# A change to a kernel

A Trainium2 kernel in raw Bass. Each change is traced through the code before it is run; then its result is given, and at the end why.

## The inputs

From the reference program:

~~~python
kernel_name = 'mk_cond_resid_d2_seqx_r2_135c8f'
~~~

The reference program's inputs, by name, type and shape:

~~~text
x: float32 [64, 128, 2048]
itok_B_0_15: int32 [64]
itok_B_78_3631: int32 [64]
L0_cond_weights: float32 [16, 128, 128]
L1_cond_log_dt: float32 [128]
L1_cond_C: float32 [128, 64, 2]
L1_cond_log_A_real: float32 [128, 64]
L1_cond_A_imag: float32 [128, 64]
L1_cond_D: float32 [128]
~~~

## The kernel

This version passes the check below. Parts that the changes do not touch are left out, as marked.

~~~python
import math
from contextlib import ExitStack
import concourse.bass as bass
from concourse import mybir
F32 = mybir.dt.float32
F16 = mybir.dt.float16
I32 = mybir.dt.int32
U8 = mybir.dt.uint8
ALU = mybir.AluOpType
ACT = mybir.ActivationFunctionType
P = 128
NB, H, T = 64, 128, 2048
NC = 16
NM = 64
Q = 256
NJ = T // Q
JJ = 2
NG = NJ // JJ
ROWS = JJ * NB
HT = H // 2
NS = 9
US = 8.0
KS = 256.0
ROUND = 1.5 * 2.0 ** 23
TWO_PI_HI = 6.28125
TWO_PI_LO = 2 * math.pi - TWO_PI_HI
LN2_HI = 0.693359375
LN2_LO = math.log(2.0) - LN2_HI
KROW = 3 * P
MUL, ADD, SUB = ALU.mult, ALU.add, ALU.subtract
TAPS = 30
PIECES = 5
BRIDGE = 9
RUNUP = 20
LENGTHS = 8
WAVES = 5
TURNED = 3
TH = 2
XS = 6
STAGES = 4
KEPT, HELD, BOTH = 10, 4, 1
KEPT_PLACES = (8, 9, 4, 5, 6, 7, 0, 1, 2, 3)
SPLIT_FROM = NB - KEPT - HELD
HELD_FROM, BOTH_FROM = NB - HELD, NB - BOTH
RING = 6
EARLY = 16
PAIRS = H // 2
UN = 4
PEELED = 3
LOOPS = (PAIRS - 4 - PEELED + 1) // UN
def ap(t, offset, dims, parts=P, first=0):
    width = 1
    for n in t.shape[1:]:
        width *= n
    return bass.AP(t, offset + first * width, [[width, parts]] + [list(d) for d in dims])
def build(nc, x, cond, length, w_in, log_dt, c_in, log_a, a_im, d_in, out):
    u_dram = nc.dram_tensor("u_scratch", [H, ROWS, NG, Q], F32, kind="Internal")
    k_dram = nc.dram_tensor("k_scratch", [H, 2, KROW], F16, kind="Internal")
    ctx = ExitStack()
    with ctx:
        def sb(name, shape, dt, where=ctx):
            return where.enter_context(nc.sbuf_tensor(name, shape, dt))
        def sem(name):
            return ctx.enter_context(nc.semaphore(name))
        cond_sb = sb("cond_sb", [1, NB], I32)
        len_i = sb("len_i", [P, 1], I32)
        len_f = sb("len_f", [P, NG + 1], F32)
        row_i = sb("row_i", [P, 1], I32)
        row_f = sb("row_f", [P, 1], F32)
        pad = sb("pad", [P, 8], F32)
        d_col = sb("d_col", [P, 1], F32)
        act_in = sb("act_in", [P, 1], F32)
        ident = sb("ident", [P, P], F32)
        eyes = sb("eyes", [P, 2, NM], F16)
        parts = sb("parts", [P, TH, 2, 2, P], F16)
        lam_v = sb("lam_v", [P, H, 2, 2], F16)
        mask_i = sb("mask_i", [P, Q], I32)
        mask = sb("mask", [P, NG, Q], U8)
        a_re, a_imt = (sb(f"alpha_{n}", [P, H, 16], F32) for n in ("re", "im"))
        b_re, b_imt = (sb(f"beta_{n}", [P, H, 16], F32) for n in ("re", "im"))
        mixing = ExitStack()
        w_f = sb("w_f", [P, NC, H], F32, mixing)
        x_f = [sb(f"x_f{i}", [P, T], F32, mixing) for i in range(XS - 2)]
        w_buf = [sb(f"w_buf{i}", [P, H], F32, mixing) for i in range(XS)]
        x_f += [sb(f"x_f{i}", [P, T], F32, mixing) for i in range(XS - 2, XS)]
        stage = [sb(f"stage{i}", [P, JJ, NG, Q], F32, mixing) for i in range(STAGES)]
        mixing.close()
        rows = ExitStack()
        u_row = [sb(f"u_row{i}", [P, 2, NG, Q], F32, rows) for i in range(3)]
        u_t = [sb(f"u_t{i}", [P, 2, 2, 2, NG * ROWS], F16, rows) for i in range(2)]
        sb("rows_pad", [P, (XS - 2) * T + (XS + NC) * H - (3 * 2 * NG * Q + 2 * 4 * NG * ROWS)], F32, rows)
        u_row += [sb("u_row3", [P, 2, NG, Q], F32, rows)]
        u_t += [sb("u_t2", [P, 2, 2, 2, NG * ROWS], F16, rows)]
        kept = [sb(f"kept{i}", [P, NG, Q], F32, rows) for i in range(KEPT)]
        rows.close()
# ... lines 96 to 108 left out
        tables = ExitStack()
        st_sb = [sb(f"st_sb{i}", [P, 2, 2, NG * ROWS], F16, tables) for i in range(2)]
        g_x = [sb(f"g_x{i}", [P, 2, Q], F32, tables) for i in range(2)]
        g_y = [sb(f"g_y{i}", [P, 2, Q], F32, tables) for i in range(2)]
        g_sb = [sb(f"g_sb{i}", [P, 2, 2, Q], F16, tables) for i in range(4)]
        gt_sb = [sb(f"gt_sb{i}", [P, 2, 2, 2, P], F16, tables) for i in range(2)]
        lam_sb = [sb(f"lam_sb{i}", [P, 2, 2, 2, NM], F16, tables) for i in range(2)]
        toep = [sb(f"toep{i}", [P, 2, 2, Q], F16, tables) for i in range(4)]
# ... lines 117 to 127 left out
        k_zero = sb("k_zero", [P, 1], F32, shaping)
        k_head = sb("k_head", [P, 2, P], F16, shaping)
        k_body = [sb(f"k_body{k}", [16, 2, HT, 16], F16, shaping) for k in range(2)]
        shaping.close()
        ring_s = ExitStack()
        ring = [sb(f"ring{i}", [P, NG, Q], F32, ring_s) for i in range(RING)]
        ring_s.close()
        outs = ExitStack()
        x_t = [sb("x_t0", [P, 2, 2, NG * ROWS], F16, outs)]
        o_last = sb("o_sb3", [P, NG, Q], F32, outs)
        x_t += [sb("x_t1", [P, 2, 2, NG * ROWS], F16, outs)]
        o_sb = [sb(f"o_sb{i}", [P, NG, Q], F32, outs) for i in range(3)] + [o_last]
        outs.close()
        sb("shaping_bytes", [P, H * 16 + 256 + NS + 1 + 13 * H + 1 + P + 2 * HT * 16], F32)
        bank = ctx.enter_context(nc.psum_tensor("bank", [P, 8, 512], F32))
        s_in = [sem(f"s_in{i}") for i in range(5)]
        s_const, s_tr, s_dve, s_pool = (sem(n) for n in ("s_const", "s_tr", "s_dve", "s_pool"))
        s_turn, s_wave, s_abs = (sem(n) for n in ("s_turn", "s_wave", "s_abs"))
        s_tab, s_msk, s_zero = (sem(n) for n in ("s_tab", "s_msk", "s_zero"))
        s_km, s_kh, s_kl, s_kd = (sem(n) for n in ("s_km", "s_kh", "s_kl", "s_kd"))
        s_x = [sem(f"s_x{i}") for i in range(XS)]
        s_w = sem("s_w")
        s_mm, s_ev = sem("s_mm"), sem("s_ev")
        s_us = [sem(f"s_us{i}") for i in range(STAGES)]
        s_ring = [sem(f"s_ring{i}") for i in range(RING)]
        s_early, s_late, s_last, s_kept = (sem(n) for n in ("s_early", "s_late", "s_last", "s_kept"))
        s_ev_dve = sem("s_ev_dve")
        s_row = [[sem(f"s_row{i}_{h}") for h in range(2)] for i in range(4)]
        s_store = [sem(f"s_store{i}") for i in range(4)]
        s_t = [sem(f"s_t{i}") for i in range(4)]
        s_ut, s_uh, s_ul = (sem(n) for n in ("s_ut", "s_uh", "s_ul"))
        s_gx, s_gs, s_gh, s_g, s_go, s_lam = (
            sem(n) for n in ("s_gx", "s_gs", "s_gh", "s_g", "s_go", "s_lam"))
        s_gt = [sem(f"s_gt{i}") for i in range(2)]
        s_st, s_sth, s_stl = (sem(n) for n in ("s_st", "s_sth", "s_stl"))
        s_ph, s_pl, s_pt = (sem(n) for n in ("s_ph", "s_pl", "s_pt"))
        s_xt, s_tz = sem("s_xt"), sem("s_tz")
        s_out, s_y, s_ov = (sem(n) for n in ("s_out", "s_y", "s_ov"))
        block = ctx.enter_context(nc.Block())
        class Chain:
            def __init__(self, eng, s):
                self.eng, self.s, self.n = eng, s, 0
            def __call__(self, ins):
                ins.then_inc(self.s, 1)
                self.n += 1
                self.eng.wait_ge(self.s, self.n)
        def slots(eng, body):
            for c in range(PAIRS + 2):
                body(0, c)
        def has(i, c):
            return not isinstance(i, int) or 0 <= c < PAIRS
        def half_buffer(n, j):
            if n < HELD_FROM:
                return kept[KEPT_PLACES[n - SPLIT_FROM]] if j else ring[(n - SPLIT_FROM) % RING]
            if j:
                return ring[(n - SPLIT_FROM) % RING]
            k = n - HELD_FROM
            t = x_f[XS - HELD // 2 + k // 2]
            return ap(t, k % 2 * NG * Q, [[Q, NG], [1, Q]])
        def split_halves(n):
            return [1] if n < HELD_FROM else [0] if n < BOTH_FROM else [0, 1]
        def wait(eng, s, value):
            if not isinstance(value, int) or value > 0:
                eng.wait_ge(s, value)
        def at(j):
            return (j % NG * JJ + j // NG) * NB
        def state(t, part, j):
            return ap(t, part * NG * ROWS + at(j), [[2 * NG * ROWS, 2], [1, NB]])
        def groups(c, h):
            return NG - 1 if c >= TURNED and h < TH else NG
        def new_state(j):
            return bank[:, 0:2, at(j - 1):at(j - 1) + NB]
        def store_last(eng, j, v):
            eng.wait_ge(s_ov, 4 * PAIRS - 1 + v)
            dst = bass.AP(out.tensor, (H - 1) * T + j * NG * Q + v * 2 * Q, [[H * T, NB], [1, 2 * Q]])
            eng.dma_start(dst, o_sb[3][j * NB:(j + 1) * NB, 2 * v:2 * v + 2, :].rearrange("p g t -> p (g t)"))\
                .then_inc(s_store[3], 16)
        @block.sync
        def _(sp):
            sp.dma_start(cond_sb[:, :], cond.rearrange("(a b) -> a b", a=1)).then_inc(s_in[3], 16)
            sp.dma_start(w_f[:, :, :], w_in.rearrange("s c d -> c s d")).then_inc(s_in[2], 16)
            def load_x(n):
                wait(sp, s_mm, n - XS + 1)
                sp.dma_start(x_f[n % XS][:, :], x[n, :, :]).then_inc(s_x[n % XS], 16)
            def store_u(n, s):
                dst = bass.AP(u_dram, n * NG * Q, [[ROWS * NG * Q, H], [NB * NG * Q, JJ], [1, NG * Q]])
                sp.dma_start(dst, stage[n % STAGES][:, :, :, :].rearrange("p j a t -> p j (a t)")).then_inc(s, 16)
            def store_half(n, j, first, last, s):
                dst = bass.AP(u_dram, (first * ROWS + j * NB + n) * NG * Q, [[ROWS * NG * Q, last - first], [1, NG * Q]])
                sp.dma_start(dst, half_buffer(n, j)[first:last, :, :].rearrange("p a t -> p (a t)")).then_inc(s, 16)
            load_x(0)
            sp.dma_start(nat[0][:, 0:NM], log_a[:, :]).then_inc(s_in[0], 16)
# ... lines 220 to 227 left out
            for n in range(NB):
                if 1 <= n <= NB - XS:
                    load_x(n + XS - 1)
                if n == LENGTHS:
                    for j in range(JJ):
                        sp.dma_start(len_i[j * NB:(j + 1) * NB, :], length.rearrange("(b a) -> b a", a=1),
                                     allow_slow_non_contiguous=True).then_inc(s_in[4], 16)
                    sp.dma_start(d_col[:, :], d_in.rearrange("(h a) -> h a", a=1)).then_inc(s_in[4], 16)
                sp.wait_ge(s_ev, 2 * (n + 1) if n < NB - 1 else 2 * NB - 1)
# ... lines 237 to 247 left out
            def load_u(i, c, h):
                wait(sp, s_ov, 4 * (UN * i + c - 4) + 2 * h + 2)
                sp.dma_start(u_row[c % 4][:, h, :, :].rearrange("p g q -> p (g q)"),
                             bass.AP(u_dram, (2 * (UN * i + c) + h) * (ROWS * NG * Q), [[NG * Q, ROWS], [1, NG * Q]]))\
                    .then_inc(s_row[c % 4][h], 16)
            def load_toeplitz(i, c):
                wait(sp, s_out, 4 * (UN * i + c - 3))
                src = bass.AP(k_dram, (UN * i + c) * (4 * KROW), [[1, P], [KROW, 4], [1, Q]])
                sp.dma_start(toep[c % 4][:, :, :, :].rearrange("p h a t -> p (h a) t"), src)\
                    .then_inc(s_t[c % 4], 16)
            def transpose_g(i, c):
                for lo in (0, NM):
                    sp.dma_start(gt_sb[c % 2][:, :, :, :, lo:lo + NM].rearrange("p h a b m -> p (h a b) m"),
                                 g_sb[c % 4][NM - lo:P - lo, :, :, :].rearrange("p h a t -> p (h a t)"),
                                 transpose=True).then_inc(s_gt[c % 2], 16)
            def transpose_parts(c):
                sp.wait_ge(s_pl, c - TURNED + 1)
                wait(sp, s_out, 4 * (c - 3))
                sp.dma_start(ap(u_t[c % 4], (NG - 1) * ROWS, [[NG * ROWS, TH * 4], [1, ROWS]]),
                             parts[:, :, :, :, :].rearrange("p h b a t -> p (h b a t)"), transpose=True)\
                    .then_inc(s_pt, 16)
            def store_out(i, c, h):
                o = 2 * (c % 2) + h
                if (c, h) == (PAIRS - 1, 1):
                    for v in range(2):
                        store_last(sp, 0, v)
                    return
                sp.wait_ge(s_ov, 4 * (UN * i + c) + 2 * h + 2)
                for j in range(JJ):
                    dst = bass.AP(out.tensor, (2 * (UN * i + c) + h) * T + j * NG * Q, [[H * T, NB], [1, NG * Q]])
                    sp.dma_start(dst, o_sb[o][j * NB:(j + 1) * NB, :, :].rearrange("p g t -> p (g t)"))\
                        .then_inc(s_store[o], 16)
            for r in range(STAGES):
                sp.wait_ge(s_us[r], 16 * len(range(r, SPLIT_FROM, STAGES)))
            for r in range(RING):
                sp.wait_ge(s_ring[r], 16 * len(range(r, BOTH_FROM - SPLIT_FROM, RING)))
            sp.wait_ge(s_early, 16 * (KEPT + HELD + BOTH))
            load_u(0, 0, 0)
            load_u(0, 0, 1)
            sp.wait_ge(s_kd, 80)
            load_toeplitz(0, 0)
            sp.wait_ge(s_g, 1)
            transpose_g(0, 0)
            for h in range(2):
                load_u(0, 1, h)
            load_toeplitz(0, 1)
            def slot(i, c):
                if c == 1:
                    sp.wait_ge(s_late, 16 * HELD)
                if c == EARLY // 2 - 2:
                    sp.wait_ge(s_kept, 16 * KEPT)
                if has(i, c + 2) and c > 0:
                    load_u(i, c + 2, 0)
                if has(i, c + 1):
                    wait(sp, s_st, 7 * (UN * i + c) - 6)
                    sp.sem_inc(s_go, 1)
                    sp.wait_ge(s_g, UN * i + c + 2)
                    sp.sem_inc(s_go, 1)
                    transpose_g(i, c + 1)
                if has(i, c - 2):
                    store_out(i, c - 2, 1)
                if c == 0:
                    for n in (NB - 2, NB - 1, NB - 4, NB - 3):
                        store_half(n, 0, EARLY, H, s_late)
                    load_u(i, c + 2, 0)
                if has(i, c + 2):
                    load_u(i, c + 2, 1)
                    load_toeplitz(i, c + 2)
                if c == 0:
                    store_half(NB - 1, 1, EARLY, H, s_last)
                elif c < EARLY // 2 - 2:
                    for n in range(SPLIT_FROM + 2 * c - 2, SPLIT_FROM + 2 * c):
                        store_half(n, 1, EARLY, H, s_kept)
                if TURNED <= c + 1 < PAIRS:
                    transpose_parts(c + 1)
                if has(i, c - 1):
                    store_out(i, c - 1, 0)
            slots(sp, slot)
# ... lines 326 to 328 left out
        def _(pool):
            do = Chain(pool, s_const)
            do(pool.memset(ident[:, :], 0.0))
            do(pool.affine_select(out=ident[:, :], in_=ident[:, :], compare_op=ALU.not_equal, fill=1.0,
                                  base=0, pattern=[[-1, P]], channel_multiplier=1))
            for n in range(NS):
                do(pool.memset(p2[:, n:n + 1], 2.0 ** n))
            do(pool.memset(quarter_turn[:, :], math.pi / 2))
            do(pool.memset(eyes[:, :, :], 0.0))
            for lo in (0, NM):
                for half in range(2):
                    part = eyes[lo:lo + NM, half, :]
                    do(pool.affine_select(out=part, in_=part, compare_op=ALU.not_equal, fill=1.0,
                                          base=0, pattern=[[-1, NM]], channel_multiplier=1))
            do(pool.iota(mask_i[:, :], pattern=[[1, Q]], base=0, channel_multiplier=0))
            do(pool.iota(row_i[:, :], pattern=[[0, 1]], base=0, channel_multiplier=NG * Q // NB))
            pool.sem_inc(s_msk, 1)
            def outer(i, c):
                r, n = c % 2, UN * i + c
                wait(pool, s_g, n - 1)
                for dst, ta, tb in ((g_x, a_re, b_re), (g_y, a_imt, b_imt)):
                    for h in range(2):
                        o = (2 * n + h) * 16
                        pool.tensor_tensor(out=ap(dst[r], h * Q, [[16, 16], [1, 16]]),
                                           in0=ap(ta, o, [[1, 16], [0, 16]]),
                                           in1=ap(tb, o, [[0, 16], [1, 16]]), op=MUL).then_inc(s_gx, 1)
                pool.wait_ge(s_gx, 4 * n + 4)
                pool.tensor_tensor(out=g_x[r][:, :, :], in0=g_x[r][:, :, :], in1=g_y[r][:, :, :], op=SUB)\
                    .then_inc(s_gs, 1)
            def outer_lo(i, c):
                pool.wait_ge(s_gh, UN * i + c + 1)
                pool.tensor_tensor(out=g_sb[c % 4][:, :, 1, :], in0=g_x[c % 2][:, :, :],
                                   in1=g_sb[c % 4][:, :, 0, :], op=SUB).then_inc(s_g, 1)
            def make_lambda(i, c):
                n = UN * i + c
                wait(pool, s_st, 7 * (n - 1))
                pool.tensor_tensor(out=lam_sb[c % 2][:, :, :, :, :].rearrange("p h a k m -> p (h a) k m"),
                                   in0=ap(eyes, 0, [[0, 4], [NM, 2], [1, NM]]),
                                   in1=ap(lam_v, 8 * n, [[2, 4], [1, 2], [0, NM]]), op=MUL).then_inc(s_lam, 1)
            def weights(n):
                sel = pool.value_load(cond_sb[0:1, n:n + 1], min_val=0, max_val=NC - 1)
                wait(pool, s_mm, n - XS + 1)
                pool.tensor_tensor(out=w_buf[n % XS][:, :], in0=ap(w_f, sel * H, [[1, H]]), in1=ident[:, :], op=ADD)\
                    .then_inc(s_w, 1)
# ... lines 373 to 375 left out
            for n in range(NB):
# ... lines 377 to 385 left out
                if n == TAPS + PIECES + XS:
                    outer_lo(0, 0)
                    outer_lo(0, 1)
                    for k in range(2):
                        pool.wait_ge(s_kl, 2 * k + 2)
                        for part in range(2):
                            dst = bass.AP(k_dram, (2 * HT * k + part) * KROW + P, [[16, 16], [2 * KROW, HT], [1, 16]])
                            pool.dma_start(dst, k_body[k][:, part, :, :]).then_inc(s_kd, 16)
                    pool.wait_ge(s_kl, PIECES)
                    pool.dma_start(k_dram.ap()[:, :, 0:P], k_head[:, :, :]).then_inc(s_kd, 16)
            def slot(i, c):
                if has(i, c + 2):
                    outer(i, c + 2)
                if has(i, c + 1):
                    make_lambda(i, c + 1)
                if has(i, c + 2):
                    outer_lo(i, c + 2)
            slots(pool, slot)
        @block.tensor
        def _(pe):
            pe.wait_ge(s_const, 2)
            for _ in range(RUNUP):
                pe.matmul(bank[:, 0, 0:P], ident[:, :], ident[:, :], start=True, stop=True)
            def taps(piece, b):
                if piece == 0:
                    pe.wait_ge(s_tab, 1)
                if piece < PIECES - 1:
                    for h in range(32):
                        last = pe.matmul(bank[0:16, b, h * 16:(h + 1) * 16], k_lhs[:, 32 * piece + h, :],
                                         b_re[:, 32 * piece + h, :], start=True, stop=True)
                else:
                    last = pe.matmul(bank[:, b, 0:1], c_top[:, :], b_re[:, 0, 0:1], start=True, stop=True)
                last.then_inc(s_km, 1)
            for n in range(NB):
                wait(pe, s_ev, 2 * (n - 1))
                if n == 1:
                    pe.wait_ge(s_in[0], 96)
                    srcs = [nat[0][:, 0:P], nat[1][:, 0:P],
                            ap(nat[2], 0, [[P, 2], [2, NM]]), ap(nat[2], 1, [[P, 2], [2, NM]])]
                    for k, src in enumerate(srcs):
                        last = pe.transpose(bank[:, 4 + k, 0:P], src, ident[:, :])
                    last.then_inc(s_tr, 1)
                    pe.wait_ge(s_dve, 4)
                piece = n - TAPS
                if 0 <= piece < PIECES:
                    taps(piece, 4 * (n % 2))
                pe.wait_ge(s_x[n % XS], 16 * (n // XS + 1))
                pe.wait_ge(s_w, n + 1)
                for k in (1, 2, 3, 0):
                    if k == 0 and 0 <= piece < PIECES:
                        pe.wait_ge(s_kl, piece + 1)
                    last = pe.matmul(bank[:, 4 * (n % 2) + k, :], w_buf[n % XS][:, :],
                                     x_f[n % XS][:, k * 512:(k + 1) * 512], start=True, stop=True)
                last.then_inc(s_mm, 1)
            def transpose_u(i, c, k):
                q, g, n = k // NG, k % NG, UN * i + c
                if g >= groups(c, q // 2):
                    return
                if k % 8 == 0:
                    pe.wait_ge(s_row[c % 4][k // 8], 16 * (i + c // 4 + 1))
                if g == 0:
                    wait(pe, s_ul, 4 * n + q - 3)
                h, tb = q // 2, q % 2
                last = pe.transpose(bank[:, 4 + q, g * P:(g + 1) * P],
                                    u_row[c % 4][:, h, g, tb * P:(tb + 1) * P], ident[:, :])
                if g == groups(c, h) - 1:
                    last.then_inc(s_ut, 1)
            SPLIT = ((0, 0), (1, 0), (0, 1))
            def inputs_to_state(i, c):
                n = UN * i + c
                pe.wait_ge(s_gt[c % 2], 32 * (UN // 2 * i + c // 2 + 1))
                pe.wait_ge(s_ul, 4 * n + 4)
                wait(pe, s_pt, 16 * (n - TURNED + 1))
                wait(pe, s_stl, 7 * n)
                for h in range(2):
                    for m, (tb, (a, b)) in enumerate((tb, ab) for tb in range(2) for ab in SPLIT):
                        last = pe.matmul(bank[:, h, 0:(NJ - 1) * NB], gt_sb[c % 2][:, h, a, 1 - tb, :],
                                         u_t[c % 4][:, h, tb, b, 0:(NJ - 1) * NB],
                                         start=(m == 0), stop=(m == 5))
                last.then_inc(s_st, 1)
            def advance(i, c, j):
                n = UN * i + c
                pe.wait_ge(s_lam, n + 1)
                pe.wait_ge(s_sth, 7 * n + j)
                pe.wait_ge(s_stl, 7 * n + j)
                for h in range(2):
                    for m, (a, b) in enumerate(SPLIT):
                        last = pe.matmul(bank[:, h, at(j):at(j) + NB],
                                         lam_sb[c % 2][:, h, a, :, :].rearrange("p k m -> p (k m)"),
                                         st_sb[c % 2][:, h, b, at(j):at(j) + NB], start=False, stop=(m == 2),
                                         skip_group_check=True)
                last.then_inc(s_st, 1)
            def out_part(i, c, k, between):
                h, gr, n = k // NG, k % NG, UN * i + c
                u, g, t, st = u_t[c % 4], g_sb[c % 4], toep[c % 4], st_sb[c % 2]
                y, col, rows_ = 2 + (k // 2) % 2, (gr % 2) * Q, slice(gr * ROWS, (gr + 1) * ROWS)
                if k == 0:
                    pe.wait_ge(s_tz, n + 1)
                    pe.wait_ge(s_xt, 2 * n + 2)
                if k % 2 == 0:
                    wait(pe, s_y, 4 * n + k // 2 - 1)
                if h == 0:
                    pe.wait_ge(s_sth, 7 * n + NG + gr)
                    pe.wait_ge(s_stl, 7 * n + NG + gr)
                first = True
                for tb in range(2):
                    for a in range(2):
                        for b in range(2 - a):
                            pe.matmul(bank[:, y, col + tb * P + NM:col + Q], u[:, h, tb, a, rows_],
                                      t[:, h, b, NM:Q - tb * P], start=first, stop=False, skip_group_check=True)
                            if first:
                                between(2 * k)
                            first = False
                    for b in range(2):
                        pe.matmul(bank[:, y, col + tb * P:col + tb * P + NM], x_t[c % 2][:, h, tb, rows_],
                                  t[:, h, b, 0:NM], start=False, stop=False, skip_group_check=True)
                for m, (a, b) in enumerate(SPLIT):
                    last = pe.matmul(bank[:, y, col:col + Q], st[:, h, a, gr * ROWS:(gr + 1) * ROWS],
                                     g[:, h, b, :], start=False, stop=(m == 2), skip_group_check=True)
                    if m == 0:
                        between(2 * k + 1)
                if k % 2 == 1:
                    last.then_inc(s_out, 1)
            def work(columns):
                pe.matmul(bank[:, 3, 0:columns], ident[:, :], ap(a_re, 0, [[1, columns]]), start=True, stop=True)
# ... lines 511 to 520 left out
            def slot(i, c):
                now, before, after = has(i, c), has(i, c - 1), has(i, c + 1)
                def between(k):
                    if after:
                        transpose_u(i, c + 1, k)
                if c == 0:
                    inputs_to_state(i, c)
                    for k in range(8):
                        if 1 <= k <= 6:
                            work(P)
                            work(P)
                            advance(i, c, k)
                        for m in (2 * k - 2, 2 * k - 1) if 1 <= k <= 6 else range(12, 16) if k == 7 else ():
                            between(m)
                    return
                for k in range(8):
                    if k == 2 and now:
                        inputs_to_state(i, c)
                    if before:
                        out_part(i, c - 1, k, between)
                    if now and k >= 2:
                        advance(i, c, k - 1)
            slots(pe, slot)
        @block.scalar
        def _(act):
            act.wait_ge(s_const, 2)
            act.activation(act_in[:, :], ident[:, 0:1], ACT.Copy)
            def waves_of_turns():
                act.wait_ge(s_turn, 1)
                act.activation(waves[:, 0:NS, :], turns, ACT.Sin, scale=6.283185)
                act.activation(waves[:, 2 * NS, :], waves[:, NS, :], ACT.Sin, scale=3.1415925).then_inc(s_abs, 1)
                act.wait_ge(s_abs, 1)
                act.activation(turns, turns, ACT.Abs).then_inc(s_abs, 1)
                act.wait_ge(s_abs, 2)
                act.activation(turns, turns, ACT.Sin, scale=-6.283185, bias=quarter_turn[:, 0:1])\
                    .then_inc(s_wave, 1)
            def taps_hi(piece, b):
                act.wait_ge(s_km, piece + 1)
                half = slice(32 * (piece % 2), 32 * (piece % 2) + 32)
                act.activation(k_body[piece // 2][:, 0, half, :].rearrange("p h a -> p (h a)"),
                               bank[0:16, b, :], ACT.Copy).then_inc(s_kh, 1)
            def g_hi(i, c):
                n = UN * i + c
                act.wait_ge(s_gs, n + 1)
                wait(act, s_out, 4 * (n - 4))
                act.activation(g_sb[c % 4][:, :, 0, :], g_x[c % 2][:, :, :], ACT.Copy).then_inc(s_gh, 1)
            act.wait_ge(s_const, 12)
            for n in range(NB):
                if TAPS <= n < TAPS + PIECES - 1:
                    taps_hi(n - TAPS, 4 * (n % 2))
                act.wait_ge(s_mm, n + 1)
                q = n - SPLIT_FROM
                if q < 0:
                    wait(act, s_us[n % STAGES], 16 * (n // STAGES))
                elif q == 0:
                    act.wait_ge(s_kd, 80)
                for j in range(JJ):
                    if q < 0:
                        to = stage[n % STAGES][:, j, :, :]
                    else:
                        to = half_buffer(n, j)
                        if n < HELD_FROM and j == 1 and KEPT_PLACES[q] < 2 * STAGES:
                            r = KEPT_PLACES[q] // 2
                            act.wait_ge(s_us[r], 16 * len(range(r, SPLIT_FROM, STAGES)))
                        if (n, j) == (NB - 1, 1):
                            continue
                        if n >= HELD_FROM or j == 0:
                            if j == (n >= HELD_FROM):
                                wait(act, s_ring[q % RING], 16 * (q // RING))
                    half = bank[:, 4 * (n % 2) + 2 * j:4 * (n % 2) + 2 * j + 2, :]
                    act.activation(to.rearrange("p a (b t) -> p (a b) t", t=P),
                                   half.rearrange("p a (b t) -> p (a b) t", t=P)[:, :, ::-1], ACT.Copy)\
                        .then_inc(s_ev, 1)
                if n == WAVES:
# ... lines 595 to 598 left out
            def u_hi(i, c, q):
                n = UN * i + c
                act.wait_ge(s_ut, 4 * n + q + 1)
                if q == 0:
                    wait(act, s_out, 4 * (n - 3))
                cols = groups(c, q // 2) * ROWS
                act.activation(u_t[c % 4][:, q // 2, q % 2, 0, 0:cols], bank[:, 4 + q, 0:cols], ACT.Copy, scale=US)\
                    .then_inc(s_uh, 1)
            def parts_hi(c):
                for h in range(TH):
                    act.wait_ge(s_row[c % 4][h], 16 * (c // 4 + 1))
                wait(act, s_pt, 16 * (c - TURNED))
                act.activation(parts[:, :, :, 0, :],
                               u_row[c % 4][:, 0:TH, NG - 1, :].rearrange("p h (b t) -> p h b t", t=P),
                               ACT.Copy, scale=US).then_inc(s_ph, 1)
            def state_hi(i, c, j):
                n = UN * i + c
                act.wait_ge(s_st, 7 * n + j)
                if j == 1:
                    wait(act, s_out, 4 * (n - 1))
                act.activation(state(st_sb[c % 2], 0, j), new_state(j), ACT.Copy).then_inc(s_sth, 1)
            def out_evac(i, c, v):
                n = UN * i + c
                o = 2 * (c % 2) + v // 2
                act.wait_ge(s_out, 4 * n + v + 1)
                if v % 2 == 0 and (c >= 2 or not isinstance(i, int)):
                    act.wait_ge(s_store[o], 32 * (UN // 2 * i + c // 2))
                act.activation(o_sb[o][:, 2 * (v % 2):2 * (v % 2) + 2, :].rearrange("p g t -> p (g t)"),
                               bank[:, 2 + v % 2, :], ACT.Copy, scale=1.0 / (US * KS)).then_inc(s_y, 1)
            for q in range(3):
                u_hi(0, 0, q)
            first = (("u", 0, 3), ("g", 2, 0), ("s", 0, 1), ("s", 0, 2), ("s", 0, 3), ("u", 1, 0), ("s", 0, 4),
                     ("s", 0, 5), ("u", 1, 1), ("s", 0, 6), ("u", 1, 2))
            def slot(i, c):
                steps = (("s", c - 1, 7), ("u", c, 3), ("o", c - 2, 3), ("g", c + 2, 0), ("u", c + 1, 0),
                         ("o", c - 1, 0), ("p", c + 1, 0), ("s", c, 1), ("s", c, 2), ("u", c + 1, 1), ("s", c, 3),
                         ("o", c - 1, 1), ("s", c, 4), ("s", c, 5), ("u", c + 1, 2),
                         ("s", c, 6), ("o", c - 1, 2))
                for what, of, k in steps if c else first:
                    if (c, what, of, k) == (1, "u", 2, 0):
                        act.wait_ge(s_late, 16 * HELD)
                    if (c, what, of, k) == (2, "o", 1, 2):
                        act.wait_ge(s_last, 16)
                    if has(i, of):
                        if what == "s":
                            state_hi(i, of, k)
                        elif what == "u":
                            u_hi(i, of, k)
                        elif what == "p":
                            if of >= TURNED:
                                parts_hi(of)
                        elif what == "o":
                            out_evac(i, of, k)
                        else:
                            g_hi(i, of)
            slots(act, slot)
            for v in range(2):
                store_last(act, 1, v)
        @block.vector
        def _(dve):
            do = Chain(dve, s_dve)
            def ts(o, a, s1, s2, op0, op1=None):
                do(dve.tensor_scalar(o, a, s1, s2, op0, op1) if op1 else dve.tensor_scalar(o, a, s1, None, op0))
            def tt(o, a, b, op):
                do(dve.tensor_tensor(out=o, in0=a, in1=b, op=op))
            def stt(o, a, s, b, op0, op1):
                do(dve.scalar_tensor_tensor(out=o, in0=a, scalar=s, in1=b, op0=op0, op1=op1))
            def exponential(o, v, k, r, p, ki):
                ts(r, v, 88.0, -87.0, ALU.min, ALU.max)
                ts(k, r, 1 / math.log(2.0), ROUND, MUL, ADD)
                ts(k, k, ROUND, None, SUB)
                stt(r, k, -LN2_HI, r, MUL, ADD)
                stt(r, k, -LN2_LO, r, MUL, ADD)
                ts(p, r, 1 / 5040, None, MUL)
                for d in (720, 120, 24, 6, 2, 1):
                    stt(p, p, 1 / d, r, ADD, MUL)
                ts(ki, k, 127.0, 2.0 ** 23, ADD, MUL)
                stt(o, p, 1.0, ki.bitcast(F32), ADD, MUL)
            def rsqrt(y, d, t):
                ts(y.bitcast(I32), d.bitcast(I32), -0.5, float(0x5F3759DF), MUL, ADD)
                for _ in range(3):
                    tt(t, y, y, MUL)
                    tt(t, t, d, MUL)
                    ts(t, t, -0.5, 1.5, MUL, ADD)
                    tt(y, y, t, MUL)
            dve.wait_ge(s_tr, 1)
            do(dve.tensor_copy(logs[:, 1, :], bank[:, 4, 0:P]))
            for k, t in enumerate((ai, cr, ci)):
                do(dve.tensor_copy(t[:, :], bank[:, 5 + k, 0:P]))
# ... lines 688 to 730 left out
            def complex_mul(o_re, o_im, x_re, x_im, y_re, y_im):
                tt(t1, x_re, y_re, MUL)
                tt(t2, x_im, y_im, MUL)
                tt(o_re, t1, t2, SUB)
                tt(t1, x_re, y_im, MUL)
                tt(t2, x_im, y_re, MUL)
                tt(o_im, t1, t2, ADD)
# ... lines 738 to 791 left out
            def product(dst, p1, f1, p2_, f2, op, z0, z, hn):
                for h0 in range(0, H, hn):
                    def v(t, o):
                        return ap(t, h0 * 16 + o, [[16, hn], [1, z]])
                    def fac(t, o):
                        return ap(t, o + h0, [[1, hn], [0, z]])
                    tmp = ap(tmp_t, 0, [[z, hn], [1, z]])
                    tt(v(dst, z0), v(p1, 0), fac(*f1), MUL)
                    tt(tmp, v(p2_, 0), fac(*f2), MUL)
                    tt(v(dst, z0), v(dst, z0), tmp, op)
# ... lines 802 to 825 left out
            for piece in range(PIECES - 1):
                dve.wait_ge(s_kh, piece + 1)
                half = slice(32 * (piece % 2), 32 * (piece % 2) + 32)
                dve.tensor_tensor(out=k_body[piece // 2][:, 1, half, :].rearrange("p h a -> p (h a)"),
# ... lines 830 to 833 left out
            dve.wait_ge(s_km, PIECES)
            tt(k_zero[:, 0:1], bank[:, 4 * ((TAPS + PIECES - 1) % 2), 0:1], d_col[:, :], ADD)
            do(dve.tensor_copy(k_head[:, 0, P - 1:P], k_zero[:, 0:1]))
            tt(k_head[:, 1, P - 1:P], k_zero[:, 0:1], k_head[:, 0, P - 1:P], SUB)
            dve.sem_inc(s_kl, 1)
            dve.wait_ge(s_mm, NB)
            dve.wait_ge(s_ring[(NB - 1 - SPLIT_FROM) % RING], 16 * ((NB - 1 - SPLIT_FROM) // RING))
            dve.tensor_copy(half_buffer(NB - 1, 1).rearrange("p a (b t) -> p (a b) t", t=P),
                            bank[:, 6:8, :].rearrange("p a (b t) -> p (a b) t", t=P)[:, :, ::-1]).then_inc(s_ev_dve, 1)
            def u_lo(i, c, q):
                dve.wait_ge(s_uh, 4 * (UN * i + c) + q + 1)
                t = u_t[c % 4]
                cols = groups(c, q // 2) * ROWS
                dve.scalar_tensor_tensor(out=t[:, q // 2, q % 2, 1, 0:cols], in0=bank[:, 4 + q, 0:cols], scalar=US,
                                         in1=t[:, q // 2, q % 2, 0, 0:cols], op0=MUL, op1=SUB).then_inc(s_ul, 1)
            def parts_lo(c):
                dve.wait_ge(s_ph, c - TURNED + 1)
                dve.scalar_tensor_tensor(out=parts[:, :, :, 1, :],
                                         in0=u_row[c % 4][:, 0:TH, NG - 1, :].rearrange("p h (b t) -> p h b t", t=P),
                                         scalar=US, in1=parts[:, :, :, 0, :], op0=MUL, op1=SUB).then_inc(s_pl, 1)
            def state_lo(i, c, j):
                dve.wait_ge(s_sth, 7 * (UN * i + c) + j)
                dve.tensor_tensor(out=state(st_sb[c % 2], 1, j), in0=new_state(j),
                                  in1=state(st_sb[c % 2], 0, j), op=SUB).then_inc(s_stl, 1)
            def first_half(i, c, part):
                n = UN * i + c
                if part == 0:
                    dve.wait_ge(s_ul, 4 * n + 4)
                    wait(dve, s_pt, 16 * (n - TURNED + 1))
                    wait(dve, s_out, 4 * (n - 1))
                to = slice(NM, P) if part == 0 else slice(0, NM)
                dve.tensor_copy(x_t[c % 2][to, :, :, :].rearrange("p h b r -> p (h b) r"),
                                u_t[c % 4][NM:P, :, :, part, :].rearrange("p h b r -> p (h b) r")).then_inc(s_xt, 1)
            def fold_toeplitz(i, c):
                dve.wait_ge(s_t[c % 4], 16 * (i + c // 4 + 1))
                dve.tensor_copy(toep[c % 4][0:NM, :, :, 0:NM].rearrange("p h a t -> p (h a) t"),
                                toep[c % 4][NM:P, :, :, 0:NM].rearrange("p h a t -> p (h a) t")).then_inc(s_tz, 1)
            def overlay(i, c, v):
                dve.wait_ge(s_y, 4 * (UN * i + c) + v + 1)
                at = 4 * (c % 2) + v
                dve.memset(pad[0:1, at:at + 1], 0.0)
                g2 = slice(2 * (v % 2), 2 * (v % 2) + 2)
                dve.copy_predicated(o_sb[2 * (c % 2) + v // 2][:, g2, :].rearrange("p g (b t) -> p (g b) t", t=P),
                                    mask[:, g2, :].rearrange("p g (b t) -> p (g b) t", t=P),
                                    u_row[c % 4][:, v // 2, g2, :].rearrange("p g (b t) -> p (g b) t", t=P)[:, :, ::-1])\
                    .then_inc(s_ov, 1)
            for q in range(3):
                u_lo(0, 0, q)
            first = (("u", 0, 3), ("t", 0, 0), ("x", 0, 0), ("x", 0, 1), ("s", 0, 1), ("s", 0, 2), ("s", 0, 3),
                     ("u", 1, 0), ("s", 0, 4), ("s", 0, 5), ("u", 1, 1), ("s", 0, 6), ("u", 1, 2))
            def slot(i, c):
                steps = (("s", c - 1, 7), ("u", c, 3), ("o", c - 2, 3), ("t", c, 0), ("u", c + 1, 0),
                         ("o", c - 1, 0), ("p", c + 1, 0), ("s", c, 1), ("x", c, 0), ("s", c, 2), ("x", c, 1), ("s", c, 3),
                         ("u", c + 1, 1), ("s", c, 4), ("o", c - 1, 1), ("s", c, 5), ("u", c + 1, 2), ("s", c, 6), ("o", c - 1, 2))
                for what, of, k in steps if c else first:
                    if has(i, of):
                        if what == "s":
                            state_lo(i, of, k)
                        elif what == "t":
                            fold_toeplitz(i, of)
                        elif what == "u":
                            u_lo(i, of, k)
                        elif what == "p":
                            if of >= TURNED:
                                parts_lo(of)
                        elif what == "x":
                            first_half(i, of, k)
                        else:
                            overlay(i, of, k)
            slots(dve, slot)
_INS = ["x", "itok_B_0_15", "itok_B_78_3631", "L0_cond_weights", "L1_cond_log_dt", "L1_cond_C",
        "L1_cond_log_A_real", "L1_cond_A_imag", "L1_cond_D"]
def kernel(**inputs):
# ... lines 907 to 912 left out
    for name in _INS:
        a = _np.ascontiguousarray(inputs[name])
        arrays[f"in_{name}"] = a
        args.append(nc.dram_tensor(f"in_{name}", a.shape, _mybir.dt.from_np(a.dtype), kind="ExternalInput").ap())
    shape = arrays["in_x"].shape
    args.append(nc.dram_tensor("out_0", shape, _mybir.dt.float32, kind="ExternalOutput").ap())
# ... lines 919 to 922 left out
~~~

## The check

Each version is built for the chip and then run in the instruction-level simulator with its race detector on. The run must end, and the outputs must be finite and agree with the reference within bounds. A version can fail by a data race, a semaphore race, a deadlock, NaN or inf, wrong values, a read of memory that it has not written, or a refusal by the build. The simulator fills memory that was never written with NaN and refuses most reads of bytes that still belong to an earlier tile.

## Change 1, to the kernel above

~~~diff
--- before.py
+++ after.py
@@ -33,6 +33,7 @@
 BRIDGE = 9
 RUNUP = 20
 LENGTHS = 8
+TURN = 44
 WAVES = 5
 TURNED = 3
 TH = 2
@@ -73,6 +74,7 @@
         ident = sb("ident", [P, P], F32)
         eyes = sb("eyes", [P, 2, NM], F16)
         parts = sb("parts", [P, TH, 2, 2, P], F16)
+        swap = sb("swap", [P, 2, NM], F16)
         lam_v = sb("lam_v", [P, H, 2, 2], F16)
         mask_i = sb("mask_i", [P, Q], I32)
         mask = sb("mask", [P, NG, Q], U8)
@@ -159,6 +161,7 @@
         s_gx, s_gs, s_gh, s_g, s_go, s_lam = (
             sem(n) for n in ("s_gx", "s_gs", "s_gh", "s_g", "s_go", "s_lam"))
         s_gt = [sem(f"s_gt{i}") for i in range(2)]
+        s_gturn = sem("s_gturn")
         s_st, s_sth, s_stl = (sem(n) for n in ("s_st", "s_sth", "s_stl"))
         s_ph, s_pl, s_pt = (sem(n) for n in ("s_ph", "s_pl", "s_pt"))
         s_xt, s_tz = sem("s_xt"), sem("s_tz")
@@ -286,8 +289,6 @@
             load_u(0, 0, 1)
             sp.wait_ge(s_kd, 80)
             load_toeplitz(0, 0)
-            sp.wait_ge(s_g, 1)
-            transpose_g(0, 0)
             for h in range(2):
                 load_u(0, 1, h)
             load_toeplitz(0, 1)
@@ -298,7 +299,7 @@
                     sp.wait_ge(s_kept, 16 * KEPT)
                 if has(i, c + 2) and c > 0:
                     load_u(i, c + 2, 0)
-                if has(i, c + 1):
+                if has(i, c + 1) and c > 0:
                     wait(sp, s_st, 7 * (UN * i + c) - 6)
                     sp.sem_inc(s_go, 1)
                     sp.wait_ge(s_g, UN * i + c + 2)
@@ -340,6 +341,11 @@
                     part = eyes[lo:lo + NM, half, :]
                     do(pool.affine_select(out=part, in_=part, compare_op=ALU.not_equal, fill=1.0,
                                           base=0, pattern=[[-1, NM]], channel_multiplier=1))
+            do(pool.memset(swap[:, :, :], 0.0))
+            for lo in (0, NM):
+                part = swap[lo:lo + NM, 1 - lo // NM, :]
+                do(pool.affine_select(out=part, in_=part, compare_op=ALU.not_equal, fill=1.0,
+                                      base=0, pattern=[[-1, NM]], channel_multiplier=1))
             do(pool.iota(mask_i[:, :], pattern=[[1, Q]], base=0, channel_multiplier=0))
             do(pool.iota(row_i[:, :], pattern=[[0, 1]], base=0, channel_multiplier=NG * Q // NB))
             pool.sem_inc(s_msk, 1)
@@ -416,6 +422,15 @@
                 else:
                     last = pe.matmul(bank[:, b, 0:1], c_top[:, :], b_re[:, 0, 0:1], start=True, stop=True)
                 last.then_inc(s_km, 1)
+            def turned(piece, b):
+                c, h = piece // 2, piece % 2
+                pe.wait_ge(s_g, c + 1)
+                for a in range(2):
+                    for tb in range(2):
+                        k = 2 * a + tb
+                        last = pe.matmul(bank[:, b, k * P:(k + 1) * P], g_sb[c][:, h, a, tb * P:(tb + 1) * P],
+                                         swap[:, :, :].rearrange("p a m -> p (a m)"), start=True, stop=True)
+                last.then_inc(s_gturn, 1)
             for n in range(NB):
                 wait(pe, s_ev, 2 * (n - 1))
                 if n == 1:
@@ -429,11 +444,16 @@
                 piece = n - TAPS
                 if 0 <= piece < PIECES:
                     taps(piece, 4 * (n % 2))
+                turn = n - TURN
+                if 0 <= turn < 4:
+                    turned(turn, 4 * (n % 2))
                 pe.wait_ge(s_x[n % XS], 16 * (n // XS + 1))
                 pe.wait_ge(s_w, n + 1)
                 for k in (1, 2, 3, 0):
                     if k == 0 and 0 <= piece < PIECES:
                         pe.wait_ge(s_kl, piece + 1)
+                    if k == 0 and 0 <= turn < 4:
+                        pe.wait_ge(s_gt[turn // 2], 16 * (turn % 2 + 1))
                     last = pe.matmul(bank[:, 4 * (n % 2) + k, :], w_buf[n % XS][:, :],
                                      x_f[n % XS][:, k * 512:(k + 1) * 512], start=True, stop=True)
                 last.then_inc(s_mm, 1)
@@ -467,9 +487,10 @@
                 n = UN * i + c
                 pe.wait_ge(s_lam, n + 1)
                 pe.wait_ge(s_sth, 7 * n + j)
-                pe.wait_ge(s_stl, 7 * n + j)
-                for h in range(2):
-                    for m, (a, b) in enumerate(SPLIT):
+                for m, (a, b) in enumerate(SPLIT):
+                    if m == 2:
+                        pe.wait_ge(s_stl, 7 * n + j)
+                    for h in range(2):
                         last = pe.matmul(bank[:, h, at(j):at(j) + NB],
                                          lam_sb[c % 2][:, h, a, :, :].rearrange("p k m -> p (k m)"),
                                          st_sb[c % 2][:, h, b, at(j):at(j) + NB], start=False, stop=(m == 2),
@@ -568,6 +589,11 @@
             for n in range(NB):
                 if TAPS <= n < TAPS + PIECES - 1:
                     taps_hi(n - TAPS, 4 * (n % 2))
+                if TURN <= n < TURN + 4:
+                    c, h = (n - TURN) // 2, (n - TURN) % 2
+                    act.wait_ge(s_gturn, n - TURN + 1)
+                    act.activation(gt_sb[c][:, h, :, :, :].rearrange("p a b m -> p (a b m)"),
+                                   bank[:, 4 * (n % 2), :], ACT.Copy).then_inc(s_gt[c], 16)
                 act.wait_ge(s_mm, n + 1)
                 q = n - SPLIT_FROM
                 if q < 0:
@@ -611,6 +637,11 @@
                 act.activation(parts[:, :, :, 0, :],
                                u_row[c % 4][:, 0:TH, NG - 1, :].rearrange("p h (b t) -> p h b t", t=P),
                                ACT.Copy, scale=US).then_inc(s_ph, 1)
+            def fold_toeplitz(i, c):
+                act.wait_ge(s_t[c % 4], 16 * (i + c // 4 + 1))
+                act.activation(toep[c % 4][0:NM, :, :, 0:NM].rearrange("p h a t -> p (h a) t"),
+                               toep[c % 4][NM:P, :, :, 0:NM].rearrange("p h a t -> p (h a) t"), ACT.Copy)\
+                    .then_inc(s_tz, 1)
             def state_hi(i, c, j):
                 n = UN * i + c
                 act.wait_ge(s_st, 7 * n + j)
@@ -627,11 +658,11 @@
                                bank[:, 2 + v % 2, :], ACT.Copy, scale=1.0 / (US * KS)).then_inc(s_y, 1)
             for q in range(3):
                 u_hi(0, 0, q)
-            first = (("u", 0, 3), ("g", 2, 0), ("s", 0, 1), ("s", 0, 2), ("s", 0, 3), ("u", 1, 0), ("s", 0, 4),
+            first = (("u", 0, 3), ("t", 0, 0), ("g", 2, 0), ("s", 0, 1), ("s", 0, 2), ("s", 0, 3), ("u", 1, 0), ("s", 0, 4),
                      ("s", 0, 5), ("u", 1, 1), ("s", 0, 6), ("u", 1, 2))
             def slot(i, c):
                 steps = (("s", c - 1, 7), ("u", c, 3), ("o", c - 2, 3), ("g", c + 2, 0), ("u", c + 1, 0),
-                         ("o", c - 1, 0), ("p", c + 1, 0), ("s", c, 1), ("s", c, 2), ("u", c + 1, 1), ("s", c, 3),
+                         ("o", c - 1, 0), ("p", c + 1, 0), ("t", c, 0), ("s", c, 1), ("s", c, 2), ("u", c + 1, 1), ("s", c, 3),
                          ("o", c - 1, 1), ("s", c, 4), ("s", c, 5), ("u", c + 1, 2),
                          ("s", c, 6), ("o", c - 1, 2))
                 for what, of, k in steps if c else first:
@@ -649,6 +680,8 @@
                                 parts_hi(of)
                         elif what == "o":
                             out_evac(i, of, k)
+                        elif what == "t":
+                            fold_toeplitz(i, of)
                         else:
                             g_hi(i, of)
             slots(act, slot)
@@ -864,10 +897,6 @@
                 to = slice(NM, P) if part == 0 else slice(0, NM)
                 dve.tensor_copy(x_t[c % 2][to, :, :, :].rearrange("p h b r -> p (h b) r"),
                                 u_t[c % 4][NM:P, :, :, part, :].rearrange("p h b r -> p (h b) r")).then_inc(s_xt, 1)
-            def fold_toeplitz(i, c):
-                dve.wait_ge(s_t[c % 4], 16 * (i + c // 4 + 1))
-                dve.tensor_copy(toep[c % 4][0:NM, :, :, 0:NM].rearrange("p h a t -> p (h a) t"),
-                                toep[c % 4][NM:P, :, :, 0:NM].rearrange("p h a t -> p (h a) t")).then_inc(s_tz, 1)
             def overlay(i, c, v):
                 dve.wait_ge(s_y, 4 * (UN * i + c) + v + 1)
                 at = 4 * (c % 2) + v
@@ -879,18 +908,16 @@
                     .then_inc(s_ov, 1)
             for q in range(3):
                 u_lo(0, 0, q)
-            first = (("u", 0, 3), ("t", 0, 0), ("x", 0, 0), ("x", 0, 1), ("s", 0, 1), ("s", 0, 2), ("s", 0, 3),
+            first = (("u", 0, 3), ("x", 0, 0), ("x", 0, 1), ("s", 0, 1), ("s", 0, 2), ("s", 0, 3),
                      ("u", 1, 0), ("s", 0, 4), ("s", 0, 5), ("u", 1, 1), ("s", 0, 6), ("u", 1, 2))
             def slot(i, c):
-                steps = (("s", c - 1, 7), ("u", c, 3), ("o", c - 2, 3), ("t", c, 0), ("u", c + 1, 0),
-                         ("o", c - 1, 0), ("p", c + 1, 0), ("s", c, 1), ("x", c, 0), ("s", c, 2), ("x", c, 1), ("s", c, 3),
+                steps = (("s", c - 1, 7), ("u", c, 3), ("o", c - 2, 3), ("x", c, 0), ("x", c, 1), ("p", c + 1, 0),
+                         ("s", c, 1), ("u", c + 1, 0), ("s", c, 2), ("o", c - 1, 0), ("s", c, 3),
                          ("u", c + 1, 1), ("s", c, 4), ("o", c - 1, 1), ("s", c, 5), ("u", c + 1, 2), ("s", c, 6), ("o", c - 1, 2))
                 for what, of, k in steps if c else first:
                     if has(i, of):
                         if what == "s":
                             state_lo(i, of, k)
-                        elif what == "t":
-                            fold_toeplitz(i, of)
                         elif what == "u":
                             u_lo(i, of, k)
                         elif what == "p":
~~~

### Trace

1. Hunks in order.
- `TURN = 44`; new tile `swap` [P, 2, 64] F16, 256 bytes per partition; new semaphore `s_gturn`.
- SP loses `wait s_g 1` and `transpose_g(0, 0)`. In slot 0 the `s_go`/`s_g`/`transpose_g(0, 1)` group is skipped by `c > 0`.
- Pool fills `swap` with one memset and two selects.
- PE gains `turned` at n = 44..47 (bank 4*(n%2), `s_g`, `s_gturn`) and a wait on `s_gt` before k = 0.
- `advance` now loops m outside h and waits `s_stl` only at m = 2 (banks 0 and 1).
- ACT gains the copy into `gt_sb` with `s_gt` += 16, plus `fold_toeplitz` and a step "t".
- DVE loses `fold_toeplitz`, and its steps are reordered.

2. Does `swap` give what the DMA transposes gave? The old code put `g_sb[64+m]` in columns 0..63 and `g_sb[m]` in 64..127. In `swap`, lo = 0 fills partitions 0..63 of half 1 and lo = 64 fills partitions 64..127 of half 0. The matmul out[t, col] = sum over k of g[k, t]*swap[k, col] therefore gives g[64+m] at col m and g[m] at col 64+m. One term per sum keeps fp16 values exact in fp32, and the Copy back to fp16 is exact. The flat order (a, tb, m) at k = 2a + tb matches `"p a b m -> p (a b m)"`. Values agree.

3. Who orders the writes of `swap` before PE reads it? Each select goes through `do`, which waits on `s_const`, and Pool later increments `s_g` in `outer_lo`. PE waits `s_g, c + 1`. ACT's `wait_ge(s_const, 12)` counts 1+1+9+1 earlier increments, so the new ones do not move it. Ordered.

4. The bank in `turned`: at n = 44 PE has waited `s_ev` 86, so n = 42 is evacuated from banks 0..3. Four start=True products of 128 columns fill bank 0; k = 1, 2, 3 go to banks 1..3 while ACT reads bank 0. The k = 0 matmul waits `s_gt[0]` 16; at n = 45 bank 4 and 32; at n = 46, 47 `s_gt[1]` 16, 32. No shared bank without an order here.

5. Can n = 44 deadlock? Pool's `outer_lo(0, 0)` and `(0, 1)` run at its n = 41 and need `g_hi`, whose early calls lie in lines left out. Nothing in ACT's copy at n = 44 precedes what PE needs: ACT waits `s_gturn` 1, which PE gives before its matmuls. No cycle in the printed lines.

6. `s_gt[c]` is now raised by ACT first and by DMA later. `transpose_g(0, 2)` is issued in slot 1 after `s_st` >= 1, which follows `inputs_to_state(0, 0)`, which itself waited `s_gt[0]` 32. For pair 3, `s_st` >= 8 follows pair 1's wait. For c = 2 the needed 64 is 32 + 32. The waits cannot be met by the wrong increments. An increment of 16 on an activation is unusual; whether the builder refuses it is not shown.

7. `gt_sb` is written earlier, inside the mixing. `tables` may share bytes with tiles in left-out lines. PE passed `s_kl` 5 at n = 34, so the DVE shaping chain is complete before n = 44. No printed tile conflicts. `s_go` is not waited on in any printed line. The SBUF total cannot be formed from the printed declarations.

8. `fold_toeplitz` on ACT: it waits `s_t[c % 4]` 16*(c//4+1) and raises `s_tz`; PE's `out_part` waits `s_tz, n + 1`. In slot 0 it follows u(0,3), in later slots it precedes s(c,1). The next load into that `toep` waits `s_out` for the older pair. Input and output are SBUF. It closes.

9. DVE reorder: x(c,0) waits `s_out` 4*(c-1), met by PE in slot c-1, and `s_pt` 16*(c-2), issued by SP in slot c-1. For c = 3 that is 16, from `transpose_parts(3)` in SP slot 2. u(c+1,0) moves after s(c,1), but of `s_ul` PE's transposes for pair c+1 wait only for pair c's counts. No cycle appears.

10. `advance`: what else did the removed early wait on `s_stl` protect? The state read at m = 0, 1 is b = 0, covered by `s_sth`; b = 1 is read only at m = 2. Data operands are covered.

11. The PSUM side of the same wait: DVE's `state_lo(0, 0, 1)` waits `s_sth` 1 and reads `in0=new_state(j)`, which is `bank[:, 0:2, at(0):at(0) + 64]`: banks 0 and 1, all 128 partitions. PE's `advance(0, 0, 1)` also goes on at `s_sth` 1 and issues m = 0, h = 0 into `bank[:, 0, at(1):...]`, then h = 1 into bank 1, and m = 1 likewise. at(0) = 0 and at(1) = 128, so columns differ but bank and quadrants are the same. Before, `wait_ge(s_stl, 7 * n + j)` stood before every matmul and made the DVE read finish first.

12. Does any other line order them? `s_lam` comes from Pool, and `s_sth` is ACT's completion, which starts both parties. The only `s_stl` wait stands after four matmuls. For a middle trip, n = 10, j = 3: both start at `s_sth` 73, DVE reading at(2) and PE writing at(3), again banks 0 and 1. The last, j = 6, is the same. The Trainium skill's PSUM page says a TensorE write and a VectorE read on one bank and quadrant collide even at disjoint columns, raise an error and mostly spoil the read. Nothing orders this pair, so it is an unordered conflict on every advance.

13. Weighing: the turn through PE, the moved fold and the reordering close on printed lines. The PSUM conflict of step 11 is first reached at `advance(0, 0, 1)` and repeats for every pair; byte ranges do not overlap, so only a bank-wise detector flags it, and bank conflicts count as failures here. The forecast is a data race by bank conflict.

Verdict before the run: it fails with a data race (chance of passing: 22 in 100).

### Result

The version failed with a data race.

~~~text
PsumBankConflict: PSUM bank conflict (core 0): PE WRITE(bank) and the earlier DVE READ(bank) both use PSUM bank 0, partitions 0-31, and nothing orders them: the earlier instruction is DVE instruction #310 and engine PE is only synchronized with DVE instructions through #307.
Prior Instruction I-21023 : DVE TensorTensor wait:S[s_sth]>=1 out=[dt.float16@st_sb0_set+640:[[2048, 128], [1024, 2], [1, 64]]] in=[dt.float32@bank_set:[[4096, 128], [512, 2], [1, 64]], dt.float16@st_sb0_set+128:[[2048, 128], [1024, 2], [1, 64]]] op=AluOpType.subtract  update:S[s_stl]++1
Current Instruction I-4219 :  PE Matmult wait:S[s_sth]>=1 out=[dt.float32@bank_set+128:[[4096, 128], [1, 64]]] in=[dt.float16@st_sb0_set+128:[[2048, 128], [1, 64]], dt.float16@lam_sb0_set:[[512, 128], [1, 128]]] start_tensor_calc=False stop_tensor_calc=False tile_size=(128, 128) tile_position=(0, 0) 
~~~

## Trying a fix

Step 11 found it. The earlier instruction is DVE #310, `state_lo(0, 0, 1)`, reading `bank`; the current one is PE's first `advance` matmul at offset 128. Both wait `s_sth` 1, and PE knows DVE only through #307. Every bank access in `advance` needs `s_stl` first, not only m = 2.

~~~diff
--- before.py
+++ after.py
@@ -488,7 +488,6 @@
                 pe.wait_ge(s_lam, n + 1)
                 pe.wait_ge(s_sth, 7 * n + j)
+                pe.wait_ge(s_stl, 7 * n + j)
                 for m, (a, b) in enumerate(SPLIT):
-                    if m == 2:
-                        pe.wait_ge(s_stl, 7 * n + j)
                     for h in range(2):
                         last = pe.matmul(bank[:, h, at(j):at(j) + NB],
~~~

With `s_stl` at 7 * n + j before the first matmul, DVE's read of banks 0 and 1 has ended before PE writes either bank. PE already waited for the same `s_stl` count at m = 2 of the same `advance`, which signals only after its last matmul, so the moved wait closes no cycle. The product order, the turn through `swap` and the moved fold stay. No count or space changes. What remains is a fault that the early stop hid: the reordered DVE steps, `s_tz` from ACT, or later `s_gt` counts; the printed waits order all three. Chance of passing: 88 in 100.

The patched version passed the check.

The run confirms that the one moved wait suffices in the simulator; the patched version was not run on a chip. The patch cures the fault with the one order that was missing. It gives up the change's overlap of the four high-half matmuls with DVE's `state_lo`, and keeps the loop with m outside h. The turn through `swap`, the fold on ACT and the DVE order passed only together.

## Why change 1 failed

The wait on `s_stl` did two jobs: it guarded the low half of the state as a matmul operand, and it ended DVE's PSUM read before PE wrote again. Placed at `if m == 2`, it kept only the first.

The deciding rule is that of the Trainium skill's PSUM page, named in step 12: TensorE and VectorE may not access one bank and quadrant together, even at different columns. Since the DVE read itself raises `s_stl`, a wait on it before the first matmul is enough. By that page a chip is exposed too; that is not run.

The trace in hindsight. The forecast was right, by the cause reported. Steps 11 and 12 decided it: the first found DVE's read and PE's write on the same banks and quadrants, both started by `s_sth`, and the second found no other order. Its middle trip, `s_sth` 73, recounts as 7 * 10 + 3. Steps 5 and 7 rested on left-out lines, and step 6 left the builder's view of an activation increment of 16 open. The result settles that last doubt: the failing version was built and run, and the patched version keeps the increment. The turn on PE, the moved fold and the DVE reordering also stand in the patched version, which passed.

To carry over. When a wait is moved later among matmuls because only a later one reads the data it guards, check whether it also kept another engine's read or write of the same PSUM bank and quadrants ahead of the earlier matmuls' writes, even at disjoint columns.
